# Rework of the last token pair's tail: product order on TensorE, masking and summing on VectorE, and the final output stores

A Trainium2 kernel in raw Bass, reviewed for correctness before it was run.

## The reference

~~~python
import numpy as np
import jax
import jax.numpy as jnp
def _softmax(x, axis=-1):
    return jax.nn.softmax(x, axis=axis)
def _gelu(x):
    return jax.nn.gelu(x, approximate=True)
def _silu(x):
    return jax.nn.silu(x)
def _sigmoid(x):
    return jax.nn.sigmoid(x)
def _layernorm(x, axis=-1, eps=1e-05):
    m = jnp.mean(x, axis=axis, keepdims=True)
    v = jnp.var(x, axis=axis, keepdims=True)
    return (x - m) / jnp.sqrt(v + eps)
def _scatter_add(tgt, idx, src, axis=0):
    return tgt.at[idx].add(src)
def _segment_sum(src, seg, n):
    return jax.ops.segment_sum(src, seg, n)
kernel_name = 'mk_adaln_ffn_d1_seqx_r4_1817b6'
def setup_inputs(seed: int=0):
    np.random.seed(seed)
    _w = jnp.asarray
    def _rec_inputs():
        import jax
        import jax.numpy as jnp
        _rk = jax.random.key(seed)
        x = -0.000125 + 0.9999 * jax.random.normal(jax.random.fold_in(_rk, 1), (8, 256, 1024), jnp.float32)
        _lenS = 256 - jax.random.randint(jax.random.fold_in(_rk, 7), (8,), 0, max(1, 256 // 4) + 1, jnp.int32)
        _lenS2 = 256 - jax.random.randint(jax.random.fold_in(_rk, 8), (8,), 0, max(1, 256 // 4) + 1, jnp.int32)
        itok_B_0_7 = jax.random.randint(jax.random.fold_in(_rk, 11), (8,), 0, 8, jnp.int32)
        return (x, itok_B_0_7)
    x, itok_B_0_7 = _rec_inputs()
    def _L0_cond_setup():
        import jax, jax.numpy as jnp
        import numpy as np
        TOP_K = 2
        LANG_BIAS = 5.0
        SCALING = 32.0 / 16.0
        LANGUAGE_PAD_ID = -1
        key = jax.random.key(seed)
        ks = jax.random.split(key, 6)
        B, T, D, O, E, R = (4, 512, 1024, 1024, 8, 16)
        x = jax.random.normal(ks[0], (B, T, D), dtype=jnp.float32)
        language_ids = jax.random.randint(ks[1], (B,), 0, E).astype(jnp.int64)
        W = jax.random.normal(ks[2], (O, D), dtype=jnp.float32) * (1.0 / np.sqrt(D))
        Wr = jax.random.normal(ks[3], (E, D), dtype=jnp.float32) * (1.0 / np.sqrt(D))
        A = jax.random.normal(ks[4], (E, R, D), dtype=jnp.float32) * (1.0 / np.sqrt(D))
        Bm = jax.random.normal(ks[5], (O, R), dtype=jnp.float32) * 0.0
        Bm = jnp.broadcast_to(Bm, (E, O, R)) + jax.random.normal(ks[5], (E, O, R), dtype=jnp.float32) * 0.02
        return {'x': x, 'language_ids': language_ids, 'W': W, 'Wr': Wr, 'A': A, 'B': Bm}
    _L0_cond_all = _L0_cond_setup()
    _L0_cond_in = {k: v for k, v in _L0_cond_all.items() if k in ('W', 'Wr', 'A', 'B')}
    del _L0_cond_all
    def _L0_ffn_setup():
        import jax, jax.numpy as jnp
        import numpy as np
        IN_F = 1024
        OUT_F = 1024
        N_CLUSTERS = 64
        THRESHOLD = 0.01
        TEMPERATURE = 0.1
        BATCH, SEQ = (4, 512)
        key = jax.random.key(seed)
        k1, k2, k3, k4, k5 = jax.random.split(key, 5)
        s = 1.0 / np.sqrt(IN_F)
        return {'input': jax.random.normal(k1, (BATCH, SEQ, IN_F), dtype=jnp.float32), 'weight': jax.random.normal(k2, (OUT_F, IN_F), dtype=jnp.float32) * s, 'bias': jax.random.uniform(k3, (OUT_F,), dtype=jnp.float32, minval=-s, maxval=s), 'centroids': jax.random.normal(k4, (N_CLUSTERS, IN_F), dtype=jnp.float32) * s, 'assignments': jax.random.randint(k5, (OUT_F,), 0, N_CLUSTERS, dtype=jnp.int32)}
    _L0_ffn_all = _L0_ffn_setup()
    _L0_ffn_in = {k: v for k, v in _L0_ffn_all.items() if k in ('weight', 'bias', 'centroids', 'assignments')}
    del _L0_ffn_all
    return {'x': x, 'itok_B_0_7': itok_B_0_7, 'L0_cond_W': _L0_cond_in['W'], 'L0_cond_Wr': _L0_cond_in['Wr'], 'L0_cond_A': _L0_cond_in['A'], 'L0_cond_B': _L0_cond_in['B'], 'L0_ffn_weight': _L0_ffn_in['weight'], 'L0_ffn_bias': _L0_ffn_in['bias'], 'L0_ffn_centroids': _L0_ffn_in['centroids'], 'L0_ffn_assignments': _L0_ffn_in['assignments']}
def reference(x, itok_B_0_7, L0_cond_W, L0_cond_Wr, L0_cond_A, L0_cond_B, L0_ffn_weight, L0_ffn_bias, L0_ffn_centroids, L0_ffn_assignments):
    import jax
    import jax.numpy as jnp
    def _L0_cond_ref(x, language_ids, W, Wr, A, B):
        import jax, jax.numpy as jnp
        import numpy as np
        TOP_K = 2
        LANG_BIAS = 5.0
        SCALING = 32.0 / 16.0
        LANGUAGE_PAD_ID = -1
        base = jnp.einsum('btd,od->bto', x, W)
        E = Wr.shape[0]
        logits = jnp.einsum('btd,ed->bte', x.astype(jnp.float32), Wr.astype(jnp.float32))
        expert_targets = language_ids
        valid = expert_targets >= 0
        tgt = jnp.where(valid, expert_targets, 0)
        bias = jax.nn.one_hot(tgt, E, dtype=logits.dtype) * LANG_BIAS
        bias = jnp.where(valid[:, None], bias, 0.0)
        logits = logits + bias[:, None, :]
        topw, topi = jax.lax.top_k(logits, TOP_K)
        weights = jax.nn.softmax(topw, axis=-1)
        gates = jnp.sum(jax.nn.one_hot(topi, E, dtype=weights.dtype) * weights[..., None], axis=-2)
        gates = gates.astype(x.dtype)
        h = jnp.einsum('btd,erd->bter', x, A)
        lora_out = jnp.einsum('bter,bte,eor->bto', h, gates, B)
        return base + SCALING * lora_out
    def _L0_ffn_ref(input, weight, bias, centroids, assignments):
        import jax, jax.numpy as jnp
        import numpy as np
        IN_F = 1024
        OUT_F = 1024
        N_CLUSTERS = 64
        THRESHOLD = 0.01
        TEMPERATURE = 0.1
        BATCH, SEQ = (4, 512)
        shape = input.shape
        x = input.reshape(-1, shape[-1])
        dots = jax.nn.softmax(x @ centroids.T / TEMPERATURE, axis=-1)
        hits = dots > THRESHOLD
        query_sel = jnp.any(hits, axis=1)
        cluster_sel = jnp.any(hits, axis=0)
        row_sel = cluster_sel[assignments]
        dense = x @ weight.T + bias
        out = jnp.where(query_sel[:, None] & row_sel[None, :], dense, jnp.zeros((), dense.dtype))
        return out.reshape(*shape[:-1], -1)
    x = x + _L0_ffn_ref(_L0_cond_ref(x, itok_B_0_7, L0_cond_W, L0_cond_Wr, L0_cond_A, L0_cond_B), L0_ffn_weight, L0_ffn_bias, L0_ffn_centroids, L0_ffn_assignments)
    return x
_drawn_inputs = setup_inputs
def setup_inputs(seed=0):
    import zlib
    import numpy as np
    out = dict(_drawn_inputs(seed))
    spreads = {}
    factors = {'L0_cond_Wr': 4.992, 'L0_ffn_bias': 4.394}
    for name, (base, spread) in spreads.items():
        noise = np.random.default_rng([zlib.crc32(name.encode()), seed]).standard_normal(out[name].shape)
        drawn = base * np.exp(spread * noise) if base else spread * noise
        out[name] = jnp.asarray(drawn.astype(out[name].dtype))
    for name, factor in factors.items():
        out[name] = (out[name] * factor).astype(out[name].dtype)
    return out
~~~

## The kernel before

This version passed the check below.

Parts that the change does not touch are left out, as marked.

~~~python
from contextlib import ExitStack
import concourse.bass as bass
from concourse import mybir
ALU = mybir.AluOpType
ACT = mybir.ActivationFunctionType
AX_X = mybir.AxisListType.X
F32 = mybir.dt.float32
F32R = mybir.dt.float32r
BF16 = mybir.dt.bfloat16
I32 = mybir.dt.int32
U32 = mybir.dt.uint32
P = 128
HALF = 512
LANG_BIAS = 5.0
SCALING = 2.0
THRESHOLD = 0.01
TEMPERATURE = 0.1
NB, S, D, O, FO = 8, 256, 1024, 1024, 1024
E, R, C = 8, 16, 64
ER = E * R
NT = NB * S // P
NPAIR = NT // 2
KD = D // P
KO = O // P
KG = KD + 1
KH = KD // 2
AW = ER + E
AWG = AW + C
A1 = (HALF - C) // 2
A2 = (HALF - A1) // 2
PIECES = 4
JP = KO // PIECES
R11, R21, R22, T1, T2, T3, T4 = range(7)
S1, S2, S3, S4 = range(4)
ROUTER_STEPS = 11
SOFT_STEPS = 7
WARM_UP = 24
BANK_G = [3, 2]
BANK_AW = [0, 4]
BANK_HGT = 6
BANK_X, BANK_Y, BANK_V, BANK_W = range(4)
def adaln_ffn_kernel(nc, x, xt, ids, w9, awt, v1, v2, bias, assign, out):
    x_t = x.rearrange("b s d -> (b s) d")
    out_t = out.rearrange("b s d -> (b s) d")
    with ExitStack() as ctx:
        def sb(name, shape, dt, stack=ctx):
            return stack.enter_context(nc.sbuf_tensor(name, shape, dt))
        def sb_split(name, shape, stack=ctx):
            with nc.sbuf_tensor(name + "_raw", shape, F32) as raw:
                pass
            return raw, sb(name + "_lo", shape, F32R, stack)
        def sem(name):
            return ctx.enter_context(nc.semaphore(name))
        ident = sb("ident", [P, P], F32)
        gb_hi = sb("gb_hi", [P, C], F32R)
        gb_lo = sb("gb_lo", [P, C], F32R)
        onehot_a = sb("onehot_a", [C, FO], BF16)
        iota8 = sb("iota8", [P, E], F32)
        pidx = sb("pidx", [P, 1], F32)
# ... lines 60 to 63 left out
        csel = sb("csel", [C, P], BF16)
        qsel = sb("qsel", [P, NT], F32)
        rl = sb("rl", [P, 2, E], F32)
        m8 = sb("m8", [P, 2, 8], F32)
# ... lines 68 to 134 left out
        ps = ctx.enter_context(nc.psum_tensor("ps", [P, 8, HALF], F32))
# ... lines 136 to 227 left out
        def _(sp):
# ... lines 229 to 245 left out
            def load_nat(i, c):
                s = i % 2
                if i >= 2:
                    sp.wait_ge(out_stored[s][c], 16 * (i // 2))
                sp.dma_start(nat[s][c][:], x_t[(2 * i + c) * P:(2 * i + c + 1) * P, :]).then_inc(nat_landed[s][c], 16)
            def store(i, c):
                s = i % 2
                sp.wait_ge(result[c], i + 1)
                sp.dma_start(out_t[(2 * i + c) * P:(2 * i + c + 1) * P, :], nat[s][c][:]).then_inc(out_stored[s][c], 16)
            half = KO // 2 * P
            sp.dma_start(flat(wraw[0][:, 0:KO // 2, :]), w9[0, :, 0:half]).then_inc(b0_landed, 16)
# ... lines 257 to 271 left out
            sp.dma_start(flat(awt_raw[:]), awt).then_inc(awt_landed, 16)
            load_w(7)
            sp.dma_start(ids_raw[:], ids.partition_broadcast(P)).then_inc(ids_landed, 16)
            sp.dma_start(as_raw[:], assign.partition_broadcast(C)).then_inc(assign_landed, 16)
            load_w(8)
            load_w(9)
            load_xt(0, 0)
            load_xt(1, 1)
            load_w(10)
            for n in range(1, NPAIR):
                sp.wait_ge(aw_ready[0], n)
                load_xt(0, 2 * n)
                load_w(n + KG + 1)
                sp.wait_ge(aw_ready[1], n)
                load_xt(1, 2 * n + 1)
            sp.wait_ge(aw_ready[0], NPAIR)
            load_xt(0, 0)
            sp.wait_ge(aw_ready[1], NPAIR)
            load_xt(1, 1)
            sp.dma_start(bias_row[:], bias.partition_broadcast(P)).then_inc(bias_landed, 16)
            sp.wait_ge(g_ready, blocks_before(2 * KG - 1))
            for i in range(2):
                for c in range(2):
                    load_nat(i, c)
            for i in range(NPAIR):
                if i + 1 < NPAIR:
                    sp.wait_ge(s_made, i + 1)
                    sp.wait_ge(sa_split, i + 1)
                    load_xt(0, 2 * i + 2)
                    sp.wait_ge(s22_split, i + 1)
                    load_xt(1, 2 * i + 3)
                if i >= 1:
                    store(i - 1, 0)
                    store(i - 1, 1)
                    if i + 1 < NPAIR:
                        load_nat(i + 1, 0)
                        load_nat(i + 1, 1)
            i = NPAIR - 1
            store(i, 1)
            sp.wait_ge(result[0], i + 1)
            at = slice(2 * i * P, (2 * i + 1) * P)
            sp.dma_start(out_t[at, 0:HALF], nat[i % 2][0][:, 0:HALF]).then_inc(out_stored[i % 2][0], 16)
            sp.wait_ge(result[0], i + 2)
            sp.dma_start(out_t[at, HALF:FO], nat[i % 2][0][:, HALF:FO]).then_inc(out_stored[i % 2][0], 16)
            for s in range(2):
                for c in range(2):
                    sp.wait_ge(out_stored[s][c], 16 * (NPAIR // 2 + (s == i % 2 and c == 0)))
        @block.gpsimd
        def _(pool):
            nc.gpsimd.memset(ident[:], 0.0).then_inc(const_ready, 1)
            pool.wait_ge(const_ready, 1)
            nc.gpsimd.affine_select(out=ident[:], in_=ident[:], compare_op=ALU.not_equal, fill=1.0, base=0,
                                    pattern=[[-1, P]], channel_multiplier=1).then_inc(const_ready, 1)
            nc.gpsimd.iota(iota8[:], [[1, E]], base=0, channel_multiplier=0,
                           allow_small_or_imprecise_dtypes=True).then_inc(const_ready, 1)
            nc.gpsimd.iota(pidx[:], [[0, 1]], base=0, channel_multiplier=1,
                           allow_small_or_imprecise_dtypes=True).then_inc(const_ready, 1)
            nc.gpsimd.memset(ones_b[:], 1.0).then_inc(const_ready, 1)
        def raw_of(kb, cols):
            at = slice(R11, T3 + 1, T3) if kb % 2 == 0 else slice(R21, R22 + 1)
            return gop_raw[:, at, kb // 2, cols]
        def chunk_cols(c):
            return slice(A1 + c * A2, A1 + (c + 1) * A2)
        @block.scalar
        def _(act):
            def copy(dst, src):
                return nc.scalar.activation(dst, src, ACT.Copy)
            def split_w(q):
                b = q % 2
                if q >= 2:
                    act.wait_ge(g_ready, blocks_before(q - 2))
                act.wait_ge(w_landed[b], 16 * (q // 2 + 1))
                copy(w_hi[b][:], (wraw if q <= KG else w_in_place)[b][:]).then_inc(w_hi_done, 1)
            def split_v1(p):
                act.wait_ge(v1_landed[p], 16)
                j = slice(JP * p, JP * p + JP)
                copy(vt1_hi[:, j, :], vt1_raw[:, j, :]).then_inc(v1_hi, 1)
            def split_v2(p):
                act.wait_ge(v2_landed[p], 16)
                j = slice(JP * p, JP * p + JP)
                copy(vt2_hi[:, j, :], vt2_raw[:, j, :]).then_inc(v2_hi, 1)
            def r_part(jj, cols, number):
                act.wait_ge(g_evicted, number)
                copy(gop_hi_r[:, :, jj, cols], gop_raw[:, 0:3, jj, cols]).then_inc(r_hi, 1)
            def t_part(jj):
                act.wait_ge(t_made, KH + jj + 1)
                copy(gop_hi_t[:, :, jj, :], gop_raw[:, T1:T4 + 1, jj, :]).then_inc(t_hi, 1)
            h = KO // 2
            act.wait_ge(b0_landed, 16)
# ... lines 361 to 368 left out
            def split_x(c, n):
                act.wait_ge(xt_landed[c], 16 * (n + 1))
                if n == 0:
                    act.wait_ge(w_split, KG + c)
                else:
                    act.wait_ge(aw_ready[c], n)
                copy(xt_hi[c][:], xt_raw[c][:]).then_inc(xt_hi_done[c], 1)
            for m in range(KG):
                if m == KD:
                    split_x(0, 0)
                    split_x(1, 0)
                else:
                    split_w(m + 2)
                act.wait_ge(g_ready, m + 1)
                src = ps[:, BANK_G[(m + 1) % 2], :]
                halves = src[:, 0:2 * A1].rearrange("p (h f) -> p h f", h=2)
                copy(gb3_raw[:, 0:2, 0:A1] if m == 0 else raw_of(m - 1, slice(0, A1)), halves)
                copy(gb_hi[:] if m == 0 else aw_hi[:, m - 1, AW:AWG], src[:, 2 * A1:HALF]).then_inc(g_evicted, 1)
                if 2 <= m < 2 + PIECES:
                    split_v2(m - 2)
# ... lines 389 to 418 left out
            for n in range(NPAIR):
# ... lines 420 to 432 left out
                if n >= 1:
                    softmax_exp(n - 1)
            def keep(dst, bank, i, free, kept):
                if i >= 1:
                    act.wait_ge(free, i)
                copy(u[:, dst, :], ps[:, 4 * (i % 2) + bank, :]).then_inc(kept, 1)
            def hi_a(i):
                act.wait_ge(xt_landed[0], 16 * (NPAIR + i + 1))
# ... lines 441 to 452 left out
            def hi_s(i):
# ... lines 454 to 456 left out
                else:
                    act.wait_ge(w_bank, 2 * i)
                copy(sl_s_hi[:], s_raw[:]).then_inc(ss_hi, 1)
            def hi_hgm(i):
                if i == 0:
                    act.wait_ge(aw_ready[1], NPAIR)
                if i >= 2:
                    act.wait_ge(w_bank, 2 * (i - 1))
                copy(hgm_hi[i % 2][:], hgt_all[:, 2 * i * P:(2 * i + 2) * P]).then_inc(hgm_hi_done, 1)
            hi_a(0)
            r_part(KH - 1, slice(A1, HALF), chunk_number(KD - 1, 1))
# ... lines 468 to 474 left out
            for i in range(NPAIR):
                hi_s(i)
                act.wait_ge(x_bank, 3 * i + 1)
                keep(0, BANK_X, i, result[0], p1_kept)
                if i == 0:
                    act.wait_ge(gbd_made, 1)
                    copy(gb3_hi[:], gb3_raw[:]).then_inc(gb3_hi_done, 1)
                    hi_a(1)
                    softmax_exp(NPAIR - 1)
                elif i + 1 < NPAIR:
                    hi_a(i + 1)
                    hi_22(i + 1)
                    hi_hgm(i + 1)
                act.wait_ge(x_bank, 3 * i + 2)
                keep(1, BANK_X, i, result[0], u2_kept)
                act.wait_ge(w_bank, 2 * i + 1)
                keep(3, BANK_W, i, result[1], p5_kept)
                if i == 0:
                    hi_22(1)
                    hi_hgm(1)
                act.wait_ge(x_bank, 3 * i + 3)
                keep(2, BANK_X, i, result[1], u3_kept)
                if i == 0:
                    act.wait_ge(mask_ready, 1)
                    copy(mask_row[:].rearrange("p (c f) -> p c f", c=2), ps[:, 6:8, :]).then_inc(mask_done, 1)
        @block.vector
        def _(dve):
            def rest(dst, src, hi):
                return nc.vector.tensor_tensor(dst, src, hi.bitcast(F32), ALU.subtract)
            def minus(dst, a, b):
                return nc.vector.tensor_tensor(dst, a, b, ALU.subtract)
            def split_w(q):
                b = q % 2
                dve.wait_ge(w_hi_done, q + 1)
                rest(w_lo[b][:], (wraw if q <= KG else w_in_place)[b][:], w_hi[b][:]).then_inc(w_split, 1)
            def split_v1(p):
                dve.wait_ge(v1_hi, p + 1)
                j = slice(JP * p, JP * p + JP)
                rest(vt1_lo[:, j, :], vt1_raw[:, j, :], vt1_hi[:, j, :]).then_inc(v1_split, 1)
            def split_v2(p):
                dve.wait_ge(v2_hi, p + 1)
                j = slice(JP * p, JP * p + JP)
                rest(vt2_lo[:, j, :], vt2_raw[:, j, :], vt2_hi[:, j, :]).then_inc(v2_split, 1)
            def t_sums(k, jj, cols, number):
                g = gop_raw[:, :, jj, cols]
                dve.wait_ge(g_evicted, number)
                minus(g[:, T1, :], g[:, T3, :], g[:, R11, :]).then_inc(t_step, 1)
                dve.wait_ge(t_step, 3 * k + 1)
                minus(g[:, T3, :], g[:, R22, :], g[:, T3, :]).then_inc(t_step, 1)
                minus(g[:, T2, :], g[:, R22, :], g[:, T1, :]).then_inc(t_step, 1)
                dve.wait_ge(t_step, 3 * k + 3)
                minus(g[:, T4, :], g[:, T2, :], g[:, R21, :]).then_inc(t_made, 1)
            def r_rest(k, jj, cols):
                dve.wait_ge(t_made, k + 1)
                dve.wait_ge(r_hi, k + 1)
                rest(gop_lo[:, 0:3, jj, cols], gop_raw[:, 0:3, jj, cols], gop_hi_r[:, :, jj, cols]).then_inc(gop_split, 1)
            def t_rest(jj):
                dve.wait_ge(t_hi, jj + 1)
                rest(gop_lo[:, T1:T4 + 1, jj, :], gop_raw[:, T1:T4 + 1, jj, :], gop_hi_t[:, :, jj, :]).then_inc(gop_split, 1)
            h = KO // 2
            dve.wait_ge(b0_hi, 1)
# ... lines 536 to 546 left out
            def set_up():
# ... lines 548 to 551 left out
                nc.vector.tensor_tensor(lang_bias[:], ids_raw[:].unsqueeze(2).broadcast_to([P, NB, E]),
                                        iota8[:].unsqueeze(1).broadcast_to([P, NB, E]),
                                        ALU.is_equal).then_inc(setup_step, 1)
                nc.vector.tensor_scalar(as_neg[:], as_raw[:], 0.0, float(C), ALU.is_lt, ALU.mult).then_inc(setup_step, 1)
                dve.wait_ge(setup_step, 3)
                nc.vector.tensor_scalar(lang_bias[:], lang_bias[:], LANG_BIAS, None, ALU.mult).then_inc(setup_step, 1)
                nc.vector.tensor_tensor(as_neg[:], as_raw[:], as_neg[:], ALU.add).then_inc(setup_step, 1)
                dve.wait_ge(setup_step, 5)
                nc.vector.tensor_scalar(as_neg[:], as_neg[:], 0.0, float(C - 1), ALU.max, ALU.min).then_inc(setup_step, 1)
# ... lines 561 to 586 left out
            def route(n):
# ... lines 588 to 591 left out
                nc.vector.tensor_tensor(rl[:], aw[:, :, ER:AW], lang_bias[:, n:n + 1, :].broadcast_to([P, 2, E]),
                                        ALU.add).then_inc(router, 1)
                dve.wait_ge(router, base + 1)
                for c in range(2):
# ... lines 596 to 605 left out
                dve.wait_ge(e2_ready, n + 1)
                nc.vector.tensor_scalar(den[:], e2[:], 1.0, 1.0 / SCALING, ALU.add, ALU.mult).then_inc(router, 1)
                dve.wait_ge(router, base + 8)
                nc.vector.reciprocal(wts[:, :, 0], den[:]).then_inc(router, 1)
                dve.wait_ge(router, base + 9)
                nc.vector.tensor_tensor(wts[:, :, 1], wts[:, :, 0], e2[:], ALU.mult).then_inc(router, 1)
                dve.wait_ge(router, base + 10)
                nc.vector.tensor_tensor(pick[:], pick[:], wts[:].unsqueeze(3).broadcast_to([P, 2, 2, E]),
                                        ALU.mult).then_inc(router, 1)
                dve.wait_ge(router, base + 11)
                nc.vector.tensor_tensor(gates[:], pick[:, :, 0, :], pick[:, :, 1, :],
                                        ALU.add).then_inc(gates_ready, 1)
                dve.wait_ge(gates_ready, n + 1)
                nc.vector.tensor_tensor(hg[:].rearrange("p c (e r) -> p c e r", r=R),
                                        aw[:, :, 0:ER].rearrange("p c (e r) -> p c e r", r=R),
                                        gates[:].unsqueeze(3).broadcast_to([P, 2, E, R]),
                                        ALU.mult).then_inc(hg_ready, 1)
            def split_hgt(n):
                dve.wait_ge(hgt_hi_done, n + 1)
                rest(hgt_lo[:], hgt_all[:, 2 * n * P:(2 * n + 2) * P], hgt_hi[:]).then_inc(hgt_split, 1)
            def softmax_max(n):
# ... lines 627 to 629 left out
                dve.wait_ge(soft, base + 1)
                nc.vector.tensor_scalar(negb[:], mx[:], -1.0 / TEMPERATURE, None, ALU.mult).then_inc(soft, 1)
            def softmax_hits(n):
                base = SOFT_STEPS * n
# ... lines 634 to 636 left out
                for c in range(2):
                    nc.vector.tensor_scalar(hits[:, c, :], ex[:, c, :], rsum[:, c:c + 1], THRESHOLD,
                                            ALU.mult, ALU.is_gt).then_inc(soft, 1)
                dve.wait_ge(soft, base + 5)
                nc.vector.tensor_reduce(qsel[:, 2 * n:2 * n + 2], hits[:], AX_X, ALU.max).then_inc(soft, 1)
                nc.vector.tensor_tensor(hit_sum[:], hit_sum[:], hits[:], ALU.add).then_inc(soft, 1)
            for n in range(1, NPAIR):
                split_x(0, n)
# ... lines 645 to 656 left out
            def s_sums(i):
                for c in range(2):
                    dve.wait_ge(xt_landed[c], 16 * (NPAIR + i + 1))
                if i >= 1:
                    dve.wait_ge(ss_split, i)
                else:
                    for c in range(2):
                        dve.wait_ge(aw_ready[c], NPAIR)
                l11, l12 = xt_raw[0][:, 0::2, :], xt_raw[0][:, 1::2, :]
                l21, l22 = xt_raw[1][:, 0::2, :], xt_raw[1][:, 1::2, :]
                nc.vector.tensor_tensor(s_raw[:, S1], l21, l22, ALU.add).then_inc(s_step, 1)
                minus(s_raw[:, S3], l11, l21).then_inc(s_step, 1)
                dve.wait_ge(s_step, 3 * i + 1)
                minus(s_raw[:, S2], s_raw[:, S1], l11).then_inc(s_step, 1)
                dve.wait_ge(s_step, 3 * i + 3)
                minus(s_raw[:, S4], l12, s_raw[:, S2]).then_inc(s_made, 1)
            def rest_a(i):
                dve.wait_ge(sa_hi, i + 1)
                rest(sl_a_lo[:], xt_raw[0][:], sl_a_hi[:]).then_inc(sa_split, 1)
            def rest_22(i):
                dve.wait_ge(s22_hi, i + 1)
                rest(sl_22_lo[:], xt_raw[1][:, 1::2, :], sl_22_hi[:]).then_inc(s22_split, 1)
            def rest_s(i):
                dve.wait_ge(ss_hi, i + 1)
                rest(sl_s_lo[:], s_raw[:], sl_s_hi[:]).then_inc(ss_split, 1)
            def rest_hgm(i):
                dve.wait_ge(hgm_hi_done, i + 1)
                rest(hgm_lo[i % 2][:], hgt_all[:, 2 * i * P:(2 * i + 2) * P], hgm_hi[i % 2][:]).then_inc(hgm_split, 1)
            t_sums(2 * KH - 1, KH - 1, slice(A1, HALF), chunk_number(KD - 1, 1))
            r_rest(2 * KH - 1, KH - 1, slice(A1, HALF))
# ... lines 687 to 696 left out
            dve.wait_ge(gb3_hi_done, 1)
            rest(gb3_lo[:], gb3_raw[:], gb3_hi[:]).then_inc(gb3_split, 1)
            def bank(i, b):
                return ps[:, 4 * (i % 2) + b, :]
            def add11(i):
                dve.wait_ge(y_bank, i + 1)
                dve.wait_ge(p1_kept, i + 1)
                nc.vector.tensor_tensor(u[:, 0, :], bank(i, BANK_Y), u[:, 0, :], ALU.add).then_inc(sum11, 1)
            def add12(i):
                dve.wait_ge(w_bank, 2 * i + 2)
                dve.wait_ge(u2_kept, i + 1)
                nc.vector.tensor_tensor(u[:, 1, :], bank(i, BANK_W), u[:, 1, :], ALU.add).then_inc(sum12, 1)
            def add22(i):
                dve.wait_ge(p5_kept, i + 1)
                dve.wait_ge(u3_kept, i + 1)
                nc.vector.tensor_tensor(u[:, 3, :], bank(i, BANK_X), u[:, 3, :], ALU.add).then_inc(sum22, 1)
            def add21(i):
                dve.wait_ge(v_bank, i + 1)
                dve.wait_ge(u3_kept, i + 1)
                minus(u[:, 2, :], u[:, 2, :], bank(i, BANK_V)).then_inc(sum21, 1)
            def base(i, c, cols=slice(0, FO)):
                at = nat[i % 2][c][:, cols]
                dve.wait_ge(nat_landed[i % 2][c], 16 * (i // 2 + 1))
                nc.vector.scalar_tensor_tensor(out=at, in0=bias_row[:, cols], scalar=qsel[:, 2 * i + c:2 * i + c + 1],
                                               in1=at, op0=ALU.mult, op1=ALU.add).then_inc(based[c], 1)
            def mask(i, c):
                w = u[:, 2 * c:2 * c + 2, :].rearrange("p h f -> p (h f)")
                first, second = (sum11, sum12) if c == 0 else (sum21, sum22)
                dve.wait_ge(first, i + 1)
                dve.wait_ge(second, i + 1)
                nc.vector.scalar_tensor_tensor(out=w, in0=w, scalar=qsel[:, 2 * i + c:2 * i + c + 1], in1=mask_row[:],
                                               op0=ALU.mult, op1=ALU.mult).then_inc(masked[c], 1)
            def finish(i, c):
                w = u[:, 2 * c:2 * c + 2, :].rearrange("p h f -> p (h f)")
                at = nat[i % 2][c][:]
                dve.wait_ge(masked[c], i + 1)
                dve.wait_ge(based[c], i + 1)
                nc.vector.tensor_tensor(at, w, at, ALU.add).then_inc(result[c], 1)
            softmax_max(NPAIR - 1)
            s_sums(1)
            add11(0)
            softmax_hits(NPAIR - 1)
            dve.wait_ge(soft, SOFT_STEPS * NPAIR)
            nc.vector.tensor_copy(hit_b[:], hit_sum[:]).then_inc(hit_ready, 1)
            rest_a(1)
            rest_22(1)
            rest_hgm(1)
            add22(0)
            add21(0)
            dve.wait_ge(count_ready, 1)
            nc.vector.tensor_scalar(csel[:], ps[0:C, 7, 0:P], 0.0, None, ALU.is_gt).then_inc(csel_ready, 1)
            add12(0)
            dve.wait_ge(mask_done, 1)
            dve.wait_ge(bias_landed, 16)
            nc.vector.tensor_tensor(bias_row[:], bias_row[:], mask_row[:], ALU.mult).then_inc(bias_masked, 1)
            dve.wait_ge(bias_masked, 1)
            for i in range(1, NPAIR):
                if i == 1:
                    base(0, 0)
                    mask(0, 0)
                    finish(0, 0)
                    rest_s(1)
                    base(0, 1)
                    mask(0, 1)
                    finish(0, 1)
                else:
                    add22(i - 1)
                    add21(i - 1)
                    base(i - 1, 1)
                    mask(i - 1, 1)
                    add12(i - 1)
                    base(i - 1, 0)
                    mask(i - 1, 0)
                    finish(i - 1, 1)
                    finish(i - 1, 0)
                    rest_s(i)
                if i + 1 < NPAIR:
                    s_sums(i + 1)
                add11(i)
                if i + 1 < NPAIR:
                    rest_a(i + 1)
                    rest_22(i + 1)
                    rest_hgm(i + 1)
            i = NPAIR - 1
            f1, f2 = slice(0, HALF), slice(HALF, FO)
            at = nat[i % 2][0]
            def mask_last(h, cols, done):
                dve.wait_ge(done, i + 1)
                nc.vector.scalar_tensor_tensor(out=u[:, h, :], in0=u[:, h, :], scalar=qsel[:, 2 * i:2 * i + 1],
                                               in1=mask_row[:, cols], op0=ALU.mult, op1=ALU.mult).then_inc(masked[0], 1)
            def finish_last(h, cols):
                dve.wait_ge(masked[0], i + 1 + h)
                dve.wait_ge(based[0], i + 1)
                nc.vector.tensor_tensor(at[:, cols], u[:, h, :], at[:, cols], ALU.add).then_inc(result[0], 1)
            base(i, 0)
            mask_last(0, f1, sum11)
            base(i, 1)
            finish_last(0, f1)
            add22(i)
            add21(i)
            mask(i, 1)
            finish(i, 1)
            add12(i)
            mask_last(1, f2, sum12)
            finish_last(1, f2)
        @block.tensor
        def _(pe):
            def three(dst, l_hi, l_lo, r_hi, r_lo, start, stop):
                nc.tensor.matmul(dst, l_hi, r_hi, start=start, stop=False, skip_group_check=True)
                nc.tensor.matmul(dst, l_hi, r_lo, start=False, stop=False, skip_group_check=True)
                return nc.tensor.matmul(dst, l_lo, r_hi, start=False, stop=stop, skip_group_check=True)
            pe.wait_ge(const_ready, 2)
            for _ in range(WARM_UP):
                nc.tensor.transpose(ps[:, 0, 0:P], ident[:], ident[:])
            for m in range(KG):
                b = m % 2
                dst = ps[:, BANK_G[(m + 1) % 2], :]
                if m >= 2:
                    pe.wait_ge(cent_split, m - 1)
                if m >= 1:
                    pe.wait_ge(w_split, m + 1)
                for j in range(KO):
                    if m == 0:
                        if j == 0:
                            pe.wait_ge(b0_split, 1)
                        if j == KO // 2:
                            pe.wait_ge(w_split, 1)
                        if j % JP == 0:
                            pe.wait_ge(v1_split, j // JP + 1)
                    last = three(dst, w_hi[b][:, j, :], w_lo[b][:, j, :], vt1_hi[:, j, :], vt1_lo[:, j, :],
                                 j == 0, j == KO - 1)
                last.then_inc(g_ready, 1)
            def chunk(n, c):
                q = KG + n
                b = q % 2
                if c == 0:
                    pe.wait_ge(w_split, q + 1)
                if n == 0:
                    pe.wait_ge(cent_split, KD + c)
                    pe.wait_ge(v2_split, PIECES)
                else:
                    pe.wait_ge(g_evicted, chunk_number(n - 1, c))
                cols = slice(2 * A2 * c, 2 * A2 * (c + 1))
                for j in range(KO):
                    last = three(ps[:, BANK_G[c], 0:2 * A2], w_hi[b][:, j, :], w_lo[b][:, j, :], vt2_hi[:, j, cols],
                                 vt2_lo[:, j, cols], j == 0, j == KO - 1)
                last.then_inc(g_ready, 1)
            def token_product(c, n):
# ... lines 845 to 850 left out
                for k in range(KD):
                    last = three(ps_aw(n)[:, c, 0:AWG], xt_hi[c][:, k, :], xt_lo[c][:, k, :], aw_hi[:, k, :],
                                 aw_lo[:, k, :], k == 0, k == KD - 1)
                last.then_inc(aw_ready[c], 1)
# ... lines 855 to 861 left out
            def lora_logits(n):
                pe.wait_ge(hgt_split, n + 1)
                for c in range(2):
                    t = slice(c * P, (c + 1) * P)
                    last = three(ps_aw(n)[:, c, AW:AWG], hgt_hi[:, t], hgt_lo[:, t], gb_hi[:], gb_lo[:], False, True)
                last.then_inc(logits_ready, 1)
            for n in range(NPAIR):
# ... lines 869 to 878 left out
            turn_hg(NPAIR - 1)
            def right(op):
                return (gop_hi_r, op) if op <= R22 else (gop_hi_t, op - T1)
            def product(i, bank, left, op, start, stop=True):
                hi, at = right(op)
                dst = ps[:, 4 * (i % 2) + bank, :]
                for k in range(KH):
                    l_hi, l_lo = left(k)
                    last = three(dst, l_hi, l_lo, hi[:, at, k, :], gop_lo[:, op, k, :], start and k == 0,
                                 stop and k == KH - 1)
                return last
            def lora(i, bank, c, half):
                t = slice(c * P, (c + 1) * P)
                return three(ps[:, 4 * (i % 2) + bank, :], hgm_hi[i % 2][:, t], hgm_lo[i % 2][:, t],
                             gb3_hi[:, half, :], gb3_lo[:, half, :], False, True)
            def l11(k):
                return sl_a_hi[:, 2 * k, :], sl_a_lo[:, 2 * k, :]
            def l12(k):
                return sl_a_hi[:, 2 * k + 1, :], sl_a_lo[:, 2 * k + 1, :]
            def l22(k):
                return sl_22_hi[:, k, :], sl_22_lo[:, k, :]
            def s_of(s):
                return lambda k: (sl_s_hi[:, s, k, :], sl_s_lo[:, s, k, :])
            def hit_counts():
                pe.wait_ge(hit_ready, 1)
                for c in range(2):
                    last = nc.tensor.matmul(ps[0:C, 7, 0:P], hit_b[:, c, :], ones_b[:], start=(c == 0), stop=(c == 1))
                last.then_inc(count_ready, 1)
            def column_mask():
                pe.wait_ge(csel_ready, 1)
                for c in range(2):
                    last = nc.tensor.matmul(ps[:, 6 + c, :], csel[:], onehot_a[:, c * HALF:(c + 1) * HALF],
                                            start=True, stop=True)
                last.then_inc(mask_ready, 1)
            def lora11(i):
                pe.wait_ge(hgm_split, i + 1)
                lora(i, BANK_Y, 0, 0).then_inc(y_bank, 1)
            def lora21(i):
                lora(i, BANK_V, 1, 2).then_inc(v_bank, 1)
            for i in range(NPAIR):
                pe.wait_ge(sa_split, i + 1)
                if i == 0:
                    pe.wait_ge(gop_split, 3 * KH - 1)
                if i == 1:
                    pe.wait_ge(exp_done, 2 * NPAIR)
                if i >= 2:
                    pe.wait_ge(sum22, i - 1)
                product(i, BANK_X, l11, R11, True).then_inc(x_bank, 1)
                if i >= 2:
                    pe.wait_ge(sum11, i - 1)
                product(i, BANK_Y, l12, R21, True, False).then_inc(l1_used, 1)
                if i >= 1:
                    lora11(i)
                pe.wait_ge(s22_split, i + 1)
                if i == 0:
                    pe.wait_ge(gop_split, 3 * KH)
                if i == 1:
                    pe.wait_ge(mask_done, 1)
                if i >= 2:
                    pe.wait_ge(sum21, i - 1)
                product(i, BANK_V, l22, T4, True, False).then_inc(l22_used, 1)
                if i >= 1:
                    lora21(i)
                if i == 0:
                    lora_logits(NPAIR - 1)
                pe.wait_ge(ss_split, i + 1)
                pe.wait_ge(p1_kept, i + 1)
                product(i, BANK_X, s_of(S2), T2, False).then_inc(x_bank, 1)
                if i >= 2:
                    pe.wait_ge(sum12, i - 1)
                product(i, BANK_W, s_of(S1), T1, True).then_inc(w_bank, 1)
                if i == 0:
                    pe.wait_ge(gb3_split, 1)
                    lora11(0)
                    lora21(0)
                pe.wait_ge(u2_kept, i + 1)
                product(i, BANK_X, s_of(S3), T3, False, False)
                lora(i, BANK_X, 1, 1).then_inc(x_bank, 1)
                if i == 0:
                    hit_counts()
                pe.wait_ge(p5_kept, i + 1)
                product(i, BANK_W, s_of(S4), R22, False, False)
                lora(i, BANK_W, 0, 1).then_inc(w_bank, 1)
                if i == 0:
                    column_mask()
_INS = ["x", "xt", "itok_B_0_7", "w9", "awt", "v1", "v2", "L0_ffn_bias", "L0_ffn_assignments"]
def laid_out(x, A, Wr, W, B, V, cent):
    import numpy as np
    xt = x.reshape(NT, P, KD, P).transpose(0, 3, 2, 1).reshape(NT, P, KD * P)
    w = W.reshape(KO, P, KD, P).transpose(2, 1, 0, 3).reshape(KD, P, KO * P)
    b = B.transpose(1, 0, 2).reshape(KO, P, ER).transpose(1, 0, 2).reshape(1, P, KO * P)
    awt = np.concatenate([A.reshape(ER, D), Wr], 0).reshape(AW, KD, P).transpose(2, 1, 0).reshape(P, KD * AW)
    def turned(v):
        v = v.reshape(v.shape[0], PIECES, JP, P).transpose(1, 3, 2, 0)
        return v.reshape(PIECES, P, -1)
    def both(lo, hi):
        return [V[lo:hi], V[HALF + lo:HALF + hi]]
    v1 = turned(np.concatenate(both(0, A1) + [cent], 0))
    v2 = turned(np.concatenate(both(A1, A1 + A2) + both(A1 + A2, HALF), 0))
    return {"xt": xt, "w9": np.concatenate([b, w], 0), "awt": awt, "v1": v1, "v2": v2}
def kernel(**inputs):
    import numpy as np
    import concourse.bacc as bacc
    from concourse.bass_utils import run_bass_kernel_spmd
    nc = bacc.Bacc("TRN2", target_bir_lowering=False, num_devices=1, dynamic_dma_scratch_size=1024)
    given = {k: np.asarray(v) for k, v in inputs.items()}
    given |= laid_out(given["x"], given["L0_cond_A"], given["L0_cond_Wr"], given["L0_cond_W"], given["L0_cond_B"],
                      given["L0_ffn_weight"], given["L0_ffn_centroids"])
    arrays, args = {}, []
    for name in _INS:
        a = np.ascontiguousarray(given[name])
        arrays[f"in_{name}"] = a
        args.append(nc.dram_tensor(f"in_{name}", a.shape, mybir.dt.from_np(a.dtype), kind="ExternalInput").ap())
    shape = given["x"].shape
    out = nc.dram_tensor("out_0", shape, F32, kind="ExternalOutput").ap()
    adaln_ffn_kernel(nc, *args, out)
    r = run_bass_kernel_spmd(nc, [arrays], core_ids=[0])
    return r.results[0]["out_0"]
~~~

## The change

The last pair's end is shortened by peeling it out of the TensorE loop and moving the `l12 * R21` product, which needs nothing from the Winograd sums, to the very end. That product is computed in two 256-column quarters, so VectorE can mask and add the first quarter while TensorE works on the second. VectorE masks the kept P1 and adds it to the output rows early, so only the Y quarters remain to be folded in. The output rows of tile 0 then leave in three stores: the right half first, then the two quarters of the left half.

~~~diff
--- before.py
+++ after.py
@@ -10,8 +10,9 @@
 I32 = mybir.dt.int32
 U32 = mybir.dt.uint32
 P = 128
 HALF = 512
+QUARTER = HALF // 2
 LANG_BIAS = 5.0
 SCALING = 2.0
 THRESHOLD = 0.01
 TEMPERATURE = 0.1
@@ -307,16 +308,16 @@
                         load_nat(i + 1, 0)
                         load_nat(i + 1, 1)
             i = NPAIR - 1
             store(i, 1)
-            sp.wait_ge(result[0], i + 1)
-            at = slice(2 * i * P, (2 * i + 1) * P)
-            sp.dma_start(out_t[at, 0:HALF], nat[i % 2][0][:, 0:HALF]).then_inc(out_stored[i % 2][0], 16)
-            sp.wait_ge(result[0], i + 2)
-            sp.dma_start(out_t[at, HALF:FO], nat[i % 2][0][:, HALF:FO]).then_inc(out_stored[i % 2][0], 16)
+            parts = [slice(HALF, FO), slice(0, QUARTER), slice(QUARTER, HALF)]
+            for n, cols in enumerate(parts):
+                sp.wait_ge(result[0], i + 2 + n)
+                sp.dma_start(out_t[2 * i * P:(2 * i + 1) * P, cols],
+                             nat[i % 2][0][:, cols]).then_inc(out_stored[i % 2][0], 16)
             for s in range(2):
                 for c in range(2):
-                    sp.wait_ge(out_stored[s][c], 16 * (NPAIR // 2 + (s == i % 2 and c == 0)))
+                    sp.wait_ge(out_stored[s][c], 16 * (NPAIR // 2 + (2 if s == i % 2 and c == 0 else 0)))
         @block.gpsimd
         def _(pool):
             nc.gpsimd.memset(ident[:], 0.0).then_inc(const_ready, 1)
             pool.wait_ge(const_ready, 1)
@@ -771,35 +772,42 @@
                     finish(i - 1, 0)
                     rest_s(i)
                 if i + 1 < NPAIR:
                     s_sums(i + 1)
-                add11(i)
-                if i + 1 < NPAIR:
+                    add11(i)
                     rest_a(i + 1)
                     rest_22(i + 1)
                     rest_hgm(i + 1)
             i = NPAIR - 1
             f1, f2 = slice(0, HALF), slice(HALF, FO)
             at = nat[i % 2][0]
-            def mask_last(h, cols, done):
-                dve.wait_ge(done, i + 1)
-                nc.vector.scalar_tensor_tensor(out=u[:, h, :], in0=u[:, h, :], scalar=qsel[:, 2 * i:2 * i + 1],
-                                               in1=mask_row[:, cols], op0=ALU.mult, op1=ALU.mult).then_inc(masked[0], 1)
-            def finish_last(h, cols):
-                dve.wait_ge(masked[0], i + 1 + h)
-                dve.wait_ge(based[0], i + 1)
-                nc.vector.tensor_tensor(at[:, cols], u[:, h, :], at[:, cols], ALU.add).then_inc(result[0], 1)
+            q0 = qsel[:, 2 * i:2 * i + 1]
+            def masked_to(dst, src, cols):
+                return nc.vector.scalar_tensor_tensor(out=dst, in0=src, scalar=q0, in1=mask_row[:, cols],
+                                                      op0=ALU.mult, op1=ALU.mult)
             base(i, 0)
-            mask_last(0, f1, sum11)
+            dve.wait_ge(p1_kept, i + 1)
+            masked_to(u[:, 0, :], u[:, 0, :], f1).then_inc(masked[0], 1)
             base(i, 1)
-            finish_last(0, f1)
+            dve.wait_ge(masked[0], i + 1)
+            dve.wait_ge(based[0], i + 1)
+            nc.vector.tensor_tensor(at[:, f1], u[:, 0, :], at[:, f1], ALU.add).then_inc(result[0], 1)
             add22(i)
             add21(i)
             mask(i, 1)
             finish(i, 1)
             add12(i)
-            mask_last(1, f2, sum12)
-            finish_last(1, f2)
+            dve.wait_ge(sum12, i + 1)
+            masked_to(u[:, 1, :], u[:, 1, :], f2).then_inc(masked[0], 1)
+            dve.wait_ge(masked[0], i + 2)
+            nc.vector.tensor_tensor(at[:, f2], u[:, 1, :], at[:, f2], ALU.add).then_inc(result[0], 1)
+            dve.wait_ge(result[0], i + 1)
+            for h in range(2):
+                cols = slice(h * QUARTER, (h + 1) * QUARTER)
+                dve.wait_ge(y_bank, i + 1 + h)
+                masked_to(u[:, 0, cols], bank(i, BANK_Y)[:, cols], cols).then_inc(masked[0], 1)
+                dve.wait_ge(masked[0], i + 3 + h)
+                nc.vector.tensor_tensor(at[:, cols], u[:, 0, cols], at[:, cols], ALU.add).then_inc(result[0], 1)
         @block.tensor
         def _(pe):
             def three(dst, l_hi, l_lo, r_hi, r_lo, start, stop):
                 nc.tensor.matmul(dst, l_hi, r_hi, start=start, stop=False, skip_group_check=True)
@@ -914,9 +922,9 @@
                 pe.wait_ge(hgm_split, i + 1)
                 lora(i, BANK_Y, 0, 0).then_inc(y_bank, 1)
             def lora21(i):
                 lora(i, BANK_V, 1, 2).then_inc(v_bank, 1)
-            for i in range(NPAIR):
+            for i in range(NPAIR - 1):
                 pe.wait_ge(sa_split, i + 1)
                 if i == 0:
                     pe.wait_ge(gop_split, 3 * KH - 1)
                 if i == 1:
@@ -960,8 +968,38 @@
                 product(i, BANK_W, s_of(S4), R22, False, False)
                 lora(i, BANK_W, 0, 1).then_inc(w_bank, 1)
                 if i == 0:
                     column_mask()
+            i = NPAIR - 1
+            pe.wait_ge(sa_split, i + 1)
+            pe.wait_ge(sum22, i - 1)
+            product(i, BANK_X, l11, R11, True).then_inc(x_bank, 1)
+            pe.wait_ge(s22_split, i + 1)
+            pe.wait_ge(sum21, i - 1)
+            product(i, BANK_V, l22, T4, True, False)
+            pe.wait_ge(hgm_split, i + 1)
+            lora21(i)
+            pe.wait_ge(ss_split, i + 1)
+            pe.wait_ge(p1_kept, i + 1)
+            product(i, BANK_X, s_of(S2), T2, False).then_inc(x_bank, 1)
+            pe.wait_ge(sum12, i - 1)
+            product(i, BANK_W, s_of(S1), T1, True).then_inc(w_bank, 1)
+            pe.wait_ge(u2_kept, i + 1)
+            product(i, BANK_X, s_of(S3), T3, False, False)
+            lora(i, BANK_X, 1, 1).then_inc(x_bank, 1)
+            pe.wait_ge(p5_kept, i + 1)
+            product(i, BANK_W, s_of(S4), R22, False, False)
+            lora(i, BANK_W, 0, 1).then_inc(w_bank, 1)
+            pe.wait_ge(sum11, i - 1)
+            for h in range(2):
+                cols = slice(h * QUARTER, (h + 1) * QUARTER)
+                dst = ps[:, 4 * (i % 2) + BANK_Y, cols]
+                for k in range(KH):
+                    l_hi, l_lo = l12(k)
+                    three(dst, l_hi, l_lo, gop_hi_r[:, R21, k, cols], gop_lo[:, R21, k, cols], k == 0, False)
+                t = slice(0, P)
+                three(dst, hgm_hi[i % 2][:, t], hgm_lo[i % 2][:, t], gb3_hi[:, 0, cols], gb3_lo[:, 0, cols], False,
+                      True).then_inc(y_bank, 1)
 _INS = ["x", "xt", "itok_B_0_7", "w9", "awt", "v1", "v2", "L0_ffn_bias", "L0_ffn_assignments"]
 def laid_out(x, A, Wr, W, B, V, cent):
     import numpy as np
     xt = x.reshape(NT, P, KD, P).transpose(0, 3, 2, 1).reshape(NT, P, KD * P)
~~~

## The check

The check is the build for the chip, then a run in the instruction-level simulator with its race detector on. The run must end, and the outputs must be finite and agree with the reference within bounds. The ways it can end:

A. it passes
B. a data race: two accesses to the same memory (SBUF, PSUM or DRAM) that nothing orders, a PSUM bank conflict among them
C. a semaphore race: a wait that different increments can meet, or an increment or clear that is not ordered with a wait and can change what the wait sees
D. deadlock or hang: instructions wait on each other for ever, whether the build finds the cycle, the simulator stops, or the run times out
E. NaN or inf turns up in an output or on the way
F. wrong values: finite, but they differ from the reference by more than the check allows
G. a read of memory that was never written or still holds another tile's data, or an access out of bounds
H. the build refuses the kernel: no space, an operand or instruction that the hardware rules do not allow, or a check of the builder such as low-precision accumulation
I. the chip stops the program with an error

## The review, before the run

Constants: NPAIR = 8, so the peeled pair is i = 7. It uses banks 4 to 7, with X = 4, Y = 5, V = 6, W = 7.

**Bank 5 (Y), the doubtful place.** TensorE writes `dst = ps[:, 4 * (i % 2) + BANK_Y, cols]` for `cols` 0:256, increments `y_bank` to 8, and goes straight on to columns 256:512. VectorE passes `dve.wait_ge(y_bank, i + 1 + h)` with h = 0 at 8 and reads `bank(i, BANK_Y)[:, cols]`, columns 0:256.
- A bank is 512 fp32 columns, so both quarters lie in one bank, on all 128 partitions.
- TensorE's second quarter has no wait between its 15 matmuls and the first quarter's. No VectorE increment holds it back, and VectorE waits only for the first quarter.
- The bytes are disjoint, but the Trainium skill ("PSUM — Partial Sum Buffer") says a TensorE write and a VectorE read of one bank and quadrant at the same time collide even at disjoint columns. It says to guard by bank, not by address.
- The overlap is also likely in time. After `w_bank` reaches 16, VectorE has three 512-column operations (`add12`, mask, add) while TensorE does the 15 matmuls of quarter 0. The first read then falls near quarter 1's matmuls.
- Quarter 1's first matmul has `start` set and clears the written-bits of the whole bank. Quarter 0's group is complete and its data stays, so the values themselves survive.

In the old code VectorE's sums read each bank only after its last write: `add11` waited for the whole Y, and `add22` waited for `u3_kept`, which also keeps ScalarE's read of X apart.

**Y bank reuse.** Pair 5 last used bank 5. `pe.wait_ge(sum11, i - 1)` needs 6, and `add11(5)` supplies the sixth. Safe.

**Other banks.** The waits on `sum22`, `sum21` and `sum12` at 6 cover pair 5. X is rewritten only after `p1_kept` and `u2_kept` reach 8, and W only after `p5_kept` does. Safe.

**Counts.**
- `y_bank`: 7 from the loop, then 8 and 9; waits at 8 and 9.
- `masked[0]`: 7, then 8, 9, 10, 11; waits match.
- `result[0]`: 7, then 8 (left half, P1), 9 (right half), 10, 11. The stores wait at 9, 10, 11 in the order right half, quarter 0, quarter 1.
- `x_bank` ends at 24, `w_bank` at 16, `v_bank` at 8, as ScalarE and VectorE expect.
- `out_stored[1][0]`: 3 earlier stores plus 3 parts give 96; the final wait is 16 * (4 + 2) = 96. The others end at 64.
- `l1_used` and `l22_used` lose their eighth increment. No operand is loaded for a ninth pair, so nothing shown should need it; the waits themselves are in omitted lines.

**SBUF reuse.** `u[:, 0, :]` is masked after `p1_kept` and added to `at[:, f1]`. `dve.wait_ge(result[0], i + 1)` then orders that read before the quarters overwrite it, and also orders the later adds into `at`. Base rows are ready through `based[0]` at 8. Each store touches columns that VectorE no longer writes.

**Deadlock.** TensorE's late Y waits only on `add11(5)`. `rest_s(7)` runs before VectorE's tail, and `sa_split`, `s22_split` and `hgm_split` at 8 come from trip 6. No cycle.

**Operands and numerics.** `gop_hi_r[:, R21, k, cols]` and `gb3_hi[:, 0, cols]` give [128, 256] moving operands into half a bank. The mask operation takes one PSUM input. Masking P1 and Y separately is the same sum, up to rounding.

Least trust: the second trip of TensorE's closing `for h in range(2)` loop against VectorE's first read of bank 5. It passes only if the detector compares bytes rather than banks.

Chances: A 23%, B 69%, C 2%, D 1%, E 1%, F 1%, G 1%, H 1%, I 1%.

Forecast: B.

## The result

The version failed with a data race.

~~~text
PsumBankConflict: PSUM bank conflict (core 0): DVE READ(ps) and the earlier PE WRITE(ps) both use PSUM bank 5, partitions 0-31, and nothing orders them: the earlier instruction is PE instruction #1907 and engine DVE is only synchronized with PE instructions through #1892. Two engines may not access one 2048-byte PSUM bank within the same 32-partition quadrant at the same time, reads included and whether or not their bytes overlap (here partitions 0-127 on PE and 0-127 on DVE): the bank is one single-ported RAM per partition and the hardware does not arbitrate. On trn2 the NEFF runs to completion and NRT reports TRAINIUM_NC_ERROR_TYPE_PSUM_COLLISION (NRT_EXEC_COMPLETED_WITH_ERR, code 1004), a colliding read can return corrupted data and a colliding Activation or DVE write is mostly dropped; measured for every pairing of a PE write, an Activation read or write and a DVE read or write in one block, clean across quadrants and across banks. Order the two with a semaphore wait, or put them on different banks. (neuron-cc's scheduler fences such pairs, in a pass concourse does not run; Tile serializes the accesses to each PSUM bank.)
Prior Instruction I-3714 :  PE Matmult out=[dt.float32@ps_set+2816:[[4096, 128], [1, 256]]] in=[dt.float32r@gb3_hi_set+256:[[1536, 128], [1, 256]], dt.float32r@hgm1_lo_set:[[256, 128], [1, 128]]] start_tensor_calc=False stop_tensor_calc=True tile_size=(128, 128) tile_position=(0, 0)  update:S[y_bank]++1
Current Instruction I-1606 : DVE TensorScalarPtr wait:S[y_bank]>=8 out=[dt.float32@u_set:[[2048, 128], [1, 256]]] in=[dt.float32@ps_set+2560:[[4096, 128], [1, 256]], dt.float32@qsel_set+14:[[16, 128], [1, 1]], dt.bfloat16@mask_row_set:[[1024, 128], [1, 256]]] op0=AluOpType.mult reverse0=False op1=AluOpType.mult reverse1=False apply_transpose=False is_tensor_scalar_addr=False is_scalar_tensor_tensor=True is_tensor_tensor_scan=False negate_second_output=False  update:S[masked0]++1
~~~

## The repair

A later version passed the same check. Against the failing version:

~~~diff
--- before.py
+++ after.py
@@ -798,19 +798,19 @@
             add12(i)
             dve.wait_ge(sum12, i + 1)
             masked_to(u[:, 1, :], u[:, 1, :], f2).then_inc(masked[0], 1)
             dve.wait_ge(masked[0], i + 2)
             nc.vector.tensor_tensor(at[:, f2], u[:, 1, :], at[:, f2], ALU.add).then_inc(result[0], 1)
             dve.wait_ge(result[0], i + 1)
             for h in range(2):
                 cols = slice(h * QUARTER, (h + 1) * QUARTER)
                 dve.wait_ge(y_bank, i + 1 + h)
-                masked_to(u[:, 0, cols], bank(i, BANK_Y)[:, cols], cols).then_inc(masked[0], 1)
+                masked_to(u[:, 0, cols], bank(i + h, BANK_Y)[:, cols], cols).then_inc(masked[0], 1)
                 dve.wait_ge(masked[0], i + 3 + h)
                 nc.vector.tensor_tensor(at[:, cols], u[:, 0, cols], at[:, cols], ALU.add).then_inc(result[0], 1)
         @block.tensor
         def _(pe):
             def three(dst, l_hi, l_lo, r_hi, r_lo, start, stop):
                 nc.tensor.matmul(dst, l_hi, r_hi, start=start, stop=False, skip_group_check=True)
                 nc.tensor.matmul(dst, l_hi, r_lo, start=False, stop=False, skip_group_check=True)
                 return nc.tensor.matmul(dst, l_lo, r_hi, start=False, stop=stop, skip_group_check=True)
             pe.wait_ge(const_ready, 2)
@@ -983,22 +983,22 @@
             product(i, BANK_X, s_of(S2), T2, False).then_inc(x_bank, 1)
             pe.wait_ge(sum12, i - 1)
             product(i, BANK_W, s_of(S1), T1, True).then_inc(w_bank, 1)
             pe.wait_ge(u2_kept, i + 1)
             product(i, BANK_X, s_of(S3), T3, False, False)
             lora(i, BANK_X, 1, 1).then_inc(x_bank, 1)
             pe.wait_ge(p5_kept, i + 1)
             product(i, BANK_W, s_of(S4), R22, False, False)
             lora(i, BANK_W, 0, 1).then_inc(w_bank, 1)
-            pe.wait_ge(sum11, i - 1)
             for h in range(2):
                 cols = slice(h * QUARTER, (h + 1) * QUARTER)
-                dst = ps[:, 4 * (i % 2) + BANK_Y, cols]
+                dst = ps[:, 4 * ((i + h) % 2) + BANK_Y, cols]
+                pe.wait_ge(sum11, i - 1 + h)
                 for k in range(KH):
                     l_hi, l_lo = l12(k)
                     three(dst, l_hi, l_lo, gop_hi_r[:, R21, k, cols], gop_lo[:, R21, k, cols], k == 0, False)
                 t = slice(0, P)
                 three(dst, hgm_hi[i % 2][:, t], hgm_lo[i % 2][:, t], gb3_hi[:, 0, cols], gb3_lo[:, 0, cols], False,
                       True).then_inc(y_bank, 1)
 _INS = ["x", "xt", "itok_B_0_7", "w9", "awt", "v1", "v2", "L0_ffn_bias", "L0_ffn_assignments"]
 def laid_out(x, A, Wr, W, B, V, cent):
     import numpy as np
~~~

## Which parts matter

Each of these was run through the same check:

- only the part of the repair at lines 807 to 807 (from `masked_to(u[:, 0, cols], bank(i, BANK_Y)[:, cols], cols).then_inc(mask`) of the failing version: failed with a data race, as before
- only the part of the repair at lines 992 to 995 (from `pe.wait_ge(sum11, i - 1)`) of the failing version: gave wrong values ("output 0 (8, 256, 1024): relative error 8.892e-02 (under 2e-2 is asked for); farthest at (7, 9, 410): -3.742902994155884 for 0.47082388401031494")

## Why

The two quarters of the last pair's Y product share one PSUM bank, and VectorE's wait before its first read covers only the first of them.

TensorE's closing loop uses `dst = ps[:, 4 * (i % 2) + BANK_Y, cols]` with i = 7. That is bank 5, columns 0:256 and then 256:512. Each quarter is KH = 4 products of three matmuls plus a lora of three, so 15 matmuls. The last one of each quarter raises `y_bank`, to 8 and then to 9.

VectorE executes `dve.wait_ge(y_bank, i + 1 + h)` with h = 0 and goes on at 8. It then reads `bank(i, BANK_Y)[:, cols]`, columns 0:256 of bank 5. No wait in the loop holds TensorE's second quarter until that read is done, or holds the read until the second quarter is done.

The message fits by number.
- The PE write is at `ps_set+2816` = 5 * 512 + 256, which is quarter 1. Its operands `hgm1_lo` and `gb3_hi_set+256` and its `update:S[y_bank]++1` make it that quarter's last matmul.
- The DVE read is at 2560 = 5 * 512 and carries `wait:S[y_bank]>=8`, so it is h = 0.
- DVE is synchronized with PE through #1892 and the write is #1907. The gap of 15 is exactly quarter 1.

The repair puts quarter 1 in another bank. `dst = ps[:, 4 * ((i + h) % 2) + BANK_Y, cols]` gives bank 5 for h = 0 and bank 1 for h = 1. `bank(i + h, BANK_Y)` makes VectorE read the same place. While quarter 0 is read from bank 5, TensorE writes only bank 1, and the read of bank 1 waits for `y_bank` at 9. This is a cure: the conflicting pair no longer exists.

The runs of parts divide the work.
- With line 807 alone, TensorE still writes both quarters to bank 5 and the h = 0 read is unchanged, so the race stays.
- With lines 992 to 995 alone, the check fails on values instead, so the TensorE side is what removes the conflict. VectorE then reads columns 256:512 of bank 5, where the last pair's second quarter no longer arrives. By the code those columns still hold pair 5's Y; `start` clears bits, not data.
- The farthest error, at (7, 9, 410), agrees. Token 7 * 256 + 9 lies in tile 14, the first tile of pair 7, and column 410 lies in quarter 1.

Neither part passes alone.

`pe.wait_ge(sum11, i - 1 + h)` keeps the old value 6 for h = 0 and asks for 7 for h = 1. It guards bank 1 against `add11(6)`, the last reader there. By the printed waits that order already holds. TensorE has waited for `p1_kept` at 8, ScalarE's `keep` had waited for `result[0]` at 7, and behind that stand `finish(6, 0)`, `mask(6, 0)` and `sum11` at 7. The repair without the new value for h = 1 was not run, so its need is not settled.

The evidence also does not say how far the two accesses overlapped in time. The tool reports missing order, with the PE write recorded earlier.

## On a chip

Yes, whenever the read falls during quarter 1's matmuls. The Trainium skill's page "PSUM — Partial Sum Buffer" reports, as measured on trn2, that a TensorE write and a VectorE read in one bank and quadrant at the same time raise `PSUM_COLLISION` even at disjoint columns, and that colliding reads mostly return wrong data. How often the timing would bring the two together here is shown by nothing above.

## The review in hindsight

The review was right, and the deciding step was to ask of bank 5 what TensorE does after raising `y_bank` to 8, instead of only whether the bytes VectorE reads are complete. It placed both quarters in one bank, counted the 15 matmuls that nothing orders, and named the second trip of the closing loop. The tool's numbers bound exactly that trip: #1892 is the last TensorE instruction that VectorE is synchronized with, and #1907 is the last one of the trip.

One step was not needed: "The overlap is also likely in time." No duration was worked out for either side, and the message rests on missing order, not on overlap. The 23% left for a pass hung on a detector that compares bytes. The skill's rule, which the review itself cited, goes by bank.

## What to carry to other kernels

When one PSUM result is split into column parts so that a reader can start early, work out the bank index of each part. Parts in one bank need an order between the read of the first and the write of the next, or separate banks; disjoint columns are not enough.
A semaphore count that proves the wanted columns complete says nothing about later writes by the same producer into that bank.
When a part moves to another bank, move the writer and the reader together: moving only the writer here ended the race and gave wrong values. Check as well what orders the first write there after the earlier readers of that bank.
